# A change to a kernel

A Trainium2 kernel in raw Bass. Each change is traced through the code before it is run; then its result is given, and at the end why.

## The inputs

From the reference program:

~~~python
kernel_name = 'mk_metaformer_d1_conv_nchw128_r2_27ddea'
_drawn_inputs = setup_inputs
def setup_inputs(seed: int=0):
    np.random.seed(seed)
    _w = jnp.asarray
    def _rec_inputs():
        import jax
        import jax.numpy as jnp
        _gk = jax.random.key(seed)
        x = -7.109e-05 + 0.9999 * jax.random.normal(jax.random.fold_in(_gk, 1), (8, 64, 128, 128), jnp.float32)
        return x
    x = _rec_inputs()
    def _L0_conv_setup():
        import jax, jax.numpy as jnp
        import numpy as np
        C = 64
        GROUPS = 8
        EPS = 1e-05
        key = jax.random.key(seed)
        ks = jax.random.split(key, 7)
        x = jax.random.normal(ks[0], (8, C, 128, 128), dtype=jnp.float32)
        gn_w = jax.random.normal(ks[1], (C,), dtype=jnp.float32) * 0.02 + 1.0
        gn_b = jax.random.normal(ks[2], (C,), dtype=jnp.float32) * 0.02
        w1 = jax.random.normal(ks[3], (C, C), dtype=jnp.float32) * (1.0 / np.sqrt(C))
        b1 = jax.random.normal(ks[4], (C,), dtype=jnp.float32) * 0.02
        w2 = jax.random.normal(ks[5], (C, C), dtype=jnp.float32) * (1.0 / np.sqrt(C))
        b2 = jax.random.normal(ks[6], (C,), dtype=jnp.float32) * 0.02
        return {'x': x, 'gn_w': gn_w, 'gn_b': gn_b, 'w1': w1, 'b1': b1, 'w2': w2, 'b2': b2}
    _L0_conv_all = _L0_conv_setup()
    _L0_conv_in = {k: v for k, v in _L0_conv_all.items() if k in ('gn_w', 'gn_b', 'w1', 'b1', 'w2', 'b2')}
    del _L0_conv_all
    def _L0_ffn_setup():
        import jax, jax.numpy as jnp
        import numpy as np
        B, S, D, E, H, O, K = (256, 1024, 64, 32, 256, 64, 8)
        key = jax.random.key(seed)
        k0, k1, k2, k3 = jax.random.split(key, 4)
        x = jax.random.normal(k0, (B, S, D), dtype=jnp.float32)
        gate_w = jax.random.normal(k1, (E, D), dtype=jnp.float32) * (1.0 / np.sqrt(D))
        gate_b = jnp.zeros((E,), dtype=jnp.float32)
        weight1 = jax.random.uniform(k2, (E, D + 1, H), dtype=jnp.float32, minval=-1.0, maxval=1.0) * (1.0 / np.sqrt(D + 1))
        weight2 = jax.random.uniform(k3, (E, H + 1, O), dtype=jnp.float32, minval=-1.0, maxval=1.0) * (1.0 / np.sqrt(H + 1))
        return {'x': x, 'gate_w': gate_w, 'gate_b': gate_b, 'weight1': weight1, 'weight2': weight2}
    _L0_ffn_all = _L0_ffn_setup()
    _L0_ffn_in = {k: v for k, v in _L0_ffn_all.items() if k in ('gate_w', 'gate_b', 'weight1', 'weight2')}
    del _L0_ffn_all
    return {'x': x, 'L0_conv_gn_w': _L0_conv_in['gn_w'], 'L0_conv_gn_b': _L0_conv_in['gn_b'], 'L0_conv_w1': _L0_conv_in['w1'], 'L0_conv_b1': _L0_conv_in['b1'], 'L0_conv_w2': _L0_conv_in['w2'], 'L0_conv_b2': _L0_conv_in['b2'], 'L0_ffn_gate_w': _L0_ffn_in['gate_w'], 'L0_ffn_gate_b': _L0_ffn_in['gate_b'], 'L0_ffn_weight1': _L0_ffn_in['weight1'], 'L0_ffn_weight2': _L0_ffn_in['weight2']}
def setup_inputs(seed=0):
    import zlib
    import numpy as np
    out = dict(_drawn_inputs(seed))
    spreads = {'L0_ffn_gate_b': (0.0, 0.8)}
    factors = {'L0_conv_gn_w': 7.238,
     'L0_conv_gn_b': 8.0,
     'L0_conv_b1': 21.524,
     'L0_conv_b2': 5.331,
     'L0_ffn_gate_w': 8.0,
     'L0_ffn_weight1': 8.0,
     'L0_ffn_weight2': 8.0}
    for name, (base, spread) in spreads.items():
        noise = np.random.default_rng([zlib.crc32(name.encode()), seed]).standard_normal(out[name].shape)
        drawn = base * np.exp(spread * noise) if base else spread * noise
        out[name] = jnp.asarray(drawn.astype(out[name].dtype))
    for name, factor in factors.items():
        out[name] = (out[name] * factor).astype(out[name].dtype)
    return out
~~~

## The kernel

This version passes the check below. Parts that the changes do not touch are left out, as marked.

~~~python
from contextlib import ExitStack
import concourse.bass as bass
from concourse import mybir
F32 = mybir.dt.float32
F32R = mybir.dt.float32r
U32 = mybir.dt.uint32
ALU = mybir.AluOpType
ACT = mybir.ActivationFunctionType
AX = mybir.AxisListType
P = 128
C = 64
HALVES = 2
NB = 8
PIX = 128 * 128
HW = PIX // HALVES
CH = 512
SUB = 256
UN = 2 * CH
NU = HW // UN
NG = NU // 2
NE = 32
K = 8
HID = 256
EPS_C = 1e-6
EPS = 1e-5
GN_GROUP = 8
GATHERS = K * NE // P
PASSES = ((0, 6), (6, 8))
ADDS = ((0, 3), (3, 6), (6, 7), (7, 8))
SCATTERS = tuple((b, g) for b0 in (0, 3) for g in range(2) for b in range(b0, b0 + 3)) + ((6, 0), (7, 0), (6, 1), (7, 1))
PIECES = 4
PIECE = HW // 2 // PIECES
RING = 6
CAND = PIECES * K
MRG = 2 * CAND + PIECES
SQC = 3
C_JOBS = {(0, 0): 0, (0, 1): 1, (0, 2): 2, (1, 0): 3, (2, 0): 4, (2, 1): 5, (2, 2): 6, (3, 0): 7}
S_JOBS = {(4, 0): 0, (4, 1): 1, (4, 2): 2, (5, 0): 3, (5, 1): 4, (5, 2): 5, (6, 0): 6, (6, 1): 7}
L_JOBS = {(1, 1): 0, (1, 2): 1, (3, 1): 2, (3, 2): 3}
E_JOBS = {(7, 1): 0, (7, 2): 1}
M_JOB = (7, 0)
L_UNITS = (0, 1, 4, 5)
VALUES_AT = {1: 0, 2: 1, 3: 2, 4: 3}
PLACES_AT = {2: 0, 3: 1, 4: 2, 5: 3}
EXPLOG_AT = {3: 0, 4: 1, 5: 2, 6: 3}
LATE_ADDS = (6, 7)
DIAGS_AT, PAIR_AT, NORM_AT = (1, 2, 3), (2, 4, 5), (4, 5, 6)
def jobs_of(it):
    p1, tl = it + 1 < NB, 1 <= it <= NB
# ... lines 50 to 61 left out
    return jobs
def job_count(it, kind, k):
    before = sum(len(jobs_of(i)) for i in range(-1, it))
    order = [jobs_of(it)[at] for at in sorted(jobs_of(it))]
    return before + order.index((kind, k)) + 1
def scaled(t, k):
    if t < NB - 1:
        return job_count(t + 1, "L", k)
    return job_count(NB - 1 + k // 2, "E", k)
def mean_count(n, k):
    return k // 2 + 1 if n == 0 else NG + 2 * (n - 1) + k // 4 + 1
def mk_metaformer_kernel(nc, x, gn_w, gn_b, w1T, b1, w2T, b2, gateT, gate_b, e_w1, e_w2, e_b2, *outs):
    ctx = ExitStack()
    with ctx:
        def sb(name, shape, dt=F32):
            return ctx.enter_context(nc.sbuf_tensor(name, shape, dt))
        def banks(name, n=1):
            return ctx.enter_context(nc.psum_tensor(name, [P, n * CH], F32))
        def sem(name):
            return ctx.enter_context(nc.semaphore(name))
        xs = [sb(f"xs{i}", [P, HW]) for i in range(2)]
        us = [sb(f"us{i}", [P, HW]) for i in range(2)]
        lg = sb("lg", [P, RING * PIECE])
        hid = sb("hid", [P, UN])
        tok = [sb(f"tok{i}", [P, HALVES, 8, C]) for i in range(2)]
        sqc = sb("sqc", [P, SQC * UN])
        sqx = sb("sqx", [P, 2 * UN])
        junk = sb("junk", [P, UN], mybir.dt.bfloat16)
        ident = sb("ident", [P, P])
        stat_w = sb("stat_w", [P, 8, 32])
        spread = sb("spread", [P, 16 * 64], F32R)
        second = sb("second", [P, 1])
        gsel = sb("gsel", [P, P])
        w1bd = sb("w1bd", [P, P])
        w1n = [sb(f"w1n{i}", [P, P]) for i in range(2)]
        cen = w1n[1]
        w2bd = sb("w2bd", [P, P])
        gbd = sb("gbd", [P, C])
        gcen = sb("gcen", [P, C])
# ... lines 101 to 105 left out
        rowoff = sb("rowoff", [P, 1])
        hi = sb("hi", [P, SUB], F32R)
        mean_s = sb("mean_s", [P, SUB], F32R)
        rstd_s = sb("rstd_s", [P, SUB], F32R)
        rstd2_s = sb("rstd2_s", [P, SUB], F32R)
        lnv, y0, ta, tb = (sb(n, [P, SUB]) for n in ("lnv", "y0", "ta", "tb"))
# ... lines 112 to 123 left out
        top_i = sb("top_i", [P, CAND], U32)
        top_hi = sb("top_hi", [P, CAND], U32)
# ... lines 126 to 141 left out
        def batches(ap):
            return ap.rearrange("p (b g c) -> p b g c", b=NB, g=GATHERS)
        rows_all = batches(sqc[:, 0:NB * GATHERS * C])
        zs = batches(sqc[:, 2 * CH:2 * CH + NB * GATHERS * C])
        ones = gsel
        ew1 = us[0][0:C + 1, :].rearrange("d (e n) -> d e n", e=NE)
        ew2 = xs[0][:, 0:NE * 2 * C].rearrange("p (e k o) -> p e k o", e=NE, k=2)
        eb2 = gbd[0:NE, :]
        eq = xs[0][:, HW // 2:HW].rearrange("p (b f i) -> p b f i", b=NB, f=GATHERS)
        late = lg[:, 2 * PIECE:4 * PIECE]
        pool_f = late[0:C + 1, 0:NE * NB + 3 * NB]
        zsq = [eq[:, 6:8].rearrange("p b f i -> p (b f i)"), late[:, CH:2 * CH]]
        diags = [eq[:, 7 - p % 2].rearrange("p f i -> p (f i)") for p in range(3)] + [late[:, 2 * CH:3 * CH]]
        hg = us[1][:, 0:4 * CH]
        ht = us[1][:, 4 * CH:5 * CH]
        eot = us[1][:, 5 * CH:7 * CH]
        zc = us[1][:, 7 * CH:9 * CH].rearrange("p (b g c) -> p b g c", b=NB, g=GATHERS)
        id2 = gcen
        eb2t = w1n[0][:, 0:NE]
        bc, cv = banks("bc", 2), banks("cv", 2)
        tl, st1, st2 = banks("tl", 2), banks("st1"), banks("st2")
        lgp, pt = tl[:, 0:CH], tl[:, CH:2 * CH]
        first_banks = [bc, cv]
        bc_of = [bc[:, 0:CH], bc[:, CH:2 * CH]]
        pc, pd = cv[:, 0:CH], cv[:, CH:2 * CH]
        gn_p = bc[:, 0:2]
        gnb_p = bc[:, 2:3]
        mrg_p = bc[:, CH:CH + 4 * MRG]
        h_banks, add_banks = (st1[:], pt, pd, pc), (st1[:], pc)
# ... lines 171 to 173 left out
        bc_filled, bc_used = sem("bc_filled"), sem("bc_used")
# ... lines 175 to 180 left out
        e_done, lcopy_done, t_done, tok_done = (sem(n) for n in ("e_done", "lcopy_done", "t_done", "tok_done"))
# ... lines 182 to 185 left out
        top_steps, top_ready, expl_done, cnd4_ready = (sem(n) for n in ("top_steps", "top_ready", "expl_done", "cnd4_ready"))
# ... lines 187 to 196 left out
        pxr_done, eq_ready, z_done, add_done, row_ready = (
            sem(n) for n in ("pxr_done", "eq_ready", "z_done", "add_done", "row_ready"))
        pex_done, ebias_ready = sem("pex_done"), sem("ebias_ready")
        pool_steps, const_steps = sem("pool_steps"), sem("const_steps")
        x_h = x.rearrange("b c (h m n) -> b h c m n", h=HALVES, m=NG)
        out_ts = [o.rearrange("(h u p t) c -> u p h (t c)", h=HALVES, u=NU, p=P) for o in outs]
        RSTD_STEPS, GN_STEPS, LN2_STEPS, TOP_STEPS, MRG_STEPS = 4, 7, 5, 11, 11
        def unit(buf, u, ring=NU):
            j = u % ring
            return buf[:, UN * j:UN * (j + 1)]
        def half_chunk(buf, u, h, sl):
            return buf[C * h:C * h + C, UN * u + CH * sl:UN * u + CH * sl + CH]
        bc_l = bc[:].rearrange("p (sl i r) -> p i sl r", sl=2, i=2)
        def place(b, i):
            return PIECE * ((PIECES * b + i) % RING)
        def piece(b, i):
            return lg[:, place(b, i):place(b, i) + PIECE]
        def used(eng, it, kind, k):
            eng.wait_ge(bc_used, job_count(it, kind, k))
        def wait(eng, s, value):
            if value > 0:
                eng.wait_ge(s, value)
        class Steps:
            def __init__(self, eng, s, base):
                self.eng, self.sem, self.base, self.n = eng, s, base, 0
            def __call__(self, ins):
                self.n += 1
                ins.then_inc(self.sem, 1)
                self.eng.wait_ge(self.sem, self.base + self.n)
        def newton(link, v, y, a, eps):
            link(nc.vector.scalar_tensor_tensor(out=a, in0=v, scalar=eps, in1=y, op0=ALU.add, op1=ALU.mult))
            link(nc.vector.scalar_tensor_tensor(out=a, in0=a, scalar=-0.5, in1=y, op0=ALU.mult, op1=ALU.mult))
# ... lines 229 to 231 left out
            def load(b, m, slot):
                for h in range(HALVES):
                    sp.dma_start(xs[slot][C * h:C * h + C, 2 * UN * m:2 * UN * (m + 1)], x_h[b, h, :, m, :]).then_inc(x_in[m], 16)
# ... lines 235 to 250 left out
            def load_weights(part):
                e = slice(NE // 8 * part, NE // 8 * (part + 1))
                if part == 0:
                    sp.wait_ge(grp_done, 7 * NG)
                    sp.dma_start(eb2, e_b2).then_inc(ew_in, 16)
                sp.dma_start(ew1[:, e], e_w1[:, e]).then_inc(ew_in, 16)
                sp.dma_start(ew2[:, e], e_w2[:, e]).then_inc(ew_in, 16)
            def store(b, u):
                sp.wait_ge(tok_done, NU * b + u + 1)
                sp.dma_start(out_ts[b][u], tok[u % 2][:].rearrange("p h t c -> p h (t c)")).then_inc(stored[u % 2], 16)
# ... lines 261 to 278 left out
        def _(pe):
            def sum_group(dst, src, m, ring, first):
                for sub in range(2):
                    for w in range(2):
                        for sl in range(2):
                            c, q, col = 2 * w + sl, 2 * m + sub, UN * ((2 * m + w) % ring) + CH * sl + SUB * sub
                            mm = pe.matmul(dst[32 * c:32 * c + 32], stat_w[:, q, :], src[:, col:col + SUB],
                                           start=first and m == 0 and sub == 0, stop=True, skip_group_check=True)
                return mm
            def conv1(b, par, u):
                if u == 0:
                    pe.wait_ge(w1n_ready, 2 * b + 1)
                wait(pe, x1_done, NU * b + u)
                for h, sl in ((0, 0), (1, 1), (0, 1), (1, 0)):
                    r = slice(C * h, C * h + C)
                    mm = pe.matmul(cv[C * sl:C * sl + C, CH * h:CH * h + CH], w1n[par][r, r], half_chunk(us[par], u, h, sl),
                                   start=True, stop=True)
                mm.then_inc(c_done, 1)
            def conv2(b, u):
                pe.wait_ge(h_done, NU * b + u + 1)
                for sl, h in ((0, 0), (1, 1), (0, 1), (1, 0)):
                    r = slice(C * sl, C * sl + C)
                    mm = pe.matmul(cv[C * h:C * h + C, CH * sl:CH * sl + CH], w2bd[r, r], hid[r, CH * h:CH * h + CH],
                                   start=True, stop=True)
                mm.then_inc(d_done, 1)
            def tokens(b, par, u):
                pe.wait_ge(x1_done, NU * b + u + 1)
                wait(pe, tok_done, NU * b + u)
                wait(pe, lcopy_done, NU * b + u)
                for k in range(8):
                    mm = pe.transpose(tl[:, P * k:P * k + P], unit(xs[par], u)[:, k:UN:8], ident[:])
                mm.then_inc(t_done, 1)
            def logits(b, par, u):
                pe.wait_ge(tok_done, NU * b + u + 1)
                for sl in range(2):
                    for sub in range(2):
                        for h in range(2):
                            c, col = 2 * sub + h, UN * u + CH * sl + SUB * sub
                            mm = pe.matmul(lgp[NE * c:NE * c + NE, SUB * sl:SUB * sl + SUB], gcen[:, NE * h:NE * h + NE],
                                           xs[par][:, col:col + SUB], start=True, stop=True)
                mm.then_inc(e_done, 1)
            def x1_sums(b, par, m):
                if m == 0:
                    wait(pe, var2_ready, b)
                if m == 2 and b == NB - 1:
                    pe.wait_ge(var2_ready, NB)
                pe.wait_ge(x1_done, NU * b + 2 * m + 2)
                sum_group(st2[:, 0:SUB], xs[par], m, NU, True)
            def x1_square_sums(b, m):
                pe.wait_ge(sqx_done, NU * b + 2 * m + 2)
                sum_group(st2[:, SUB:2 * SUB], sqx, m, 2, False).then_inc(grp_done, 1)
            def x_sums(n, m):
                if m == 0:
                    wait(pe, rstd_ready, n)
                pe.wait_ge(x_in[m], 32 * (n + 1))
                mm = sum_group(st1[:, 0:SUB], xs[n % 2], m, NU, True)
                if m % 2 == 1:
                    mm.then_inc(sumx_done, 1)
            def first_x_sums(m):
                pe.wait_ge(x_in[m], 32)
                wait(pe, mean_ready, m)
                sum_group(st2[:, 0:SUB], xs[0], m, NU, True).then_inc(sumx_done, 1)
            def xc_square_sums(n, m):
                pe.wait_ge(sqc_done, NU * n + 2 * m + 2)
                sum_group(st1[:, SUB:2 * SUB], sqc, m, SQC, n == 0).then_inc(sumsq_done, 1)
            def spread_at(it, at):
                if at in jobs_of(it):
                    spread_stat(it, *jobs_of(it)[at])
            def spread_stat(it, kind, k):
# ... lines 348 to 362 left out
                if it < 0:
                    out = first_banks[k % 2]
                    wait(pe, bc_used, job_count(it, kind, k) - 2)
                else:
                    wait(pe, bc_used, job_count(it, kind, k) - 1)
                if kind == "M":
                    pe.wait_ge(cnd4_ready, k + 1)
                    if it == NB - 1:
                        pe.wait_ge(eq_ready, 3)
                    pe.matmul(mrg_p, fold[:].rearrange("p g e -> p (g e)"), cnd4[:].rearrange("p r c -> p (r c)"),
                              start=True, stop=True).then_inc(bc_filled, 1)
                    return
                for i in range(2):
                    for sl in range(2):
                        if kind in ("L", "E"):
                            u = L_UNITS[k] + 2 * i
                            c, w = 2 * (u % 2) + sl, 4 * C * (u // 2)
                            weights, stat = spread[32 * c:32 * c + 32, w:w + 4 * C:2], rstd2_s
                        else:
                            c, w = 2 * (k % 2) + sl, 2 * C * (2 * (k // 2) + i)
                            weights, stat = spread[32 * c:32 * c + 32, w:w + 2 * C], mean_s if kind == "C" else rstd_s
                        mm = pe.matmul(out[:, CH * sl + SUB * i:CH * sl + SUB * i + SUB], weights,
                                       stat[32 * c:32 * c + 32, :], start=True, stop=True)
                mm.then_inc(bc_filled, 1)
            def norm_sums(n):
                pe.wait_ge(gnred_ready, 2 * (n + 1))
                if n == 0:
                    pe.wait_ge(const_p, 2)
                    pe.wait_ge(w_in, 16 * 18)
                pe.matmul(gn_p, gsel[:], gs[:], start=True, stop=True).then_inc(gnps_done, 1)
            def norm_bias(n):
                pe.wait_ge(gnbias_ready, n + 1)
                pe.matmul(gnb_p, w1bd[:], gt[:, 7:8], start=True, stop=True).then_inc(gnps_done, 1)
            def step(it, s):
                par, n = it % 2, it + 1
# ... lines 398 to 457 left out
            def pool_rows(b0, b1):
                for b in range(b0, b1):
                    for g in range(GATHERS):
                        mm = pe.matmul(pc[0:C, NE * b:NE * b + NE], zs[:, b, g, :], esel[:],
                                       start=(g == 0), stop=(g == GATHERS - 1))
                mm.then_inc(pool_done, 1)
            def spread_pixels(p):
                pe.wait_ge(diag_ready, p + 1)
                pe.wait_ge(bc_used, job_count(7, "L", 1) if p == 0 else job_count(7, "L", 3) if p < 3 else job_count(8, "M", 7))
                wait(pe, eq_ready, p - 1)
                pe.matmul(bc_of[p % 2], ones[:], diags[p], start=True, stop=True).then_inc(pxr_done, 1)
            pe.wait_ge(const_v, 1)
            prologue()
# ... lines 471 to 474 left out
            def experts_in(p):
                pe.wait_ge(z_ready, p + 1)
                if p == 0:
                    pe.wait_ge(x1_done, NU * NB)
                pool_rows(*PASSES[p])
            def experts_up(p):
                pe.wait_ge(pooled_ready, p + 1)
                if p == 0:
                    pe.wait_ge(ebias_ready, 1)
                    pe.wait_ge(tok_done, NU * NB)
                else:
                    pe.wait_ge(row_ready, 2)
                for e in range(NE):
                    grp, slot = e // 4, e % 4
                    mm = pe.matmul(h_banks[grp // 2][32 * slot:32 * slot + 32, HID * (grp % 2):HID * (grp % 2) + HID],
                                   pool_f[:, NB * e:NB * e + 32], ew1[:, e, :], start=True, stop=True, skip_group_check=True)
                    if e % 8 == 7:
                        mm.then_inc(l1_done, 1)
            def experts_turn(p):
                for i in range(4):
                    pe.wait_ge(gelu_done, 4 * p + i + 1)
                    for k in range(4):
                        mm = pe.transpose(h_banks[i][:, P * k:P * k + P], hg[:, CH * i + P * k:CH * i + P * k + P], ident[:])
                    mm.then_inc(t2_done, 1)
            def experts_down(p):
                pe.wait_ge(ht_ready, 4 * p + 4)
                for e in range(0, NE, 2):
                    for k in range(2):
                        for par in range(2):
                            col = 32 * (2 * (e // 4) + k) + NB * ((e + par) % 4)
                            mm = pe.matmul(pd[C * par:C * par + C, NB * (e // 2):NB * (e // 2) + NB], ew2[:, e + par, k, :],
                                           ht[:, col:col + NB], start=(k == 0), stop=(k == 1), skip_group_check=True)
                mm.then_inc(l2_done, 1)
            def expert_rows(p):
                b0, b1 = PASSES[p]
                pe.wait_ge(eo_ready, p + 1)
                for b in range(b0, b1):
                    mm = pe.matmul(pt[:, C * (b - b0):C * (b - b0) + C], eot[:, P * b:P * b + P], id2[:], start=True, stop=True)
                mm.then_inc(ob_done, 1)
            def add_rows(p):
                pe.wait_ge(z_done, p + 1)
                pe.wait_ge(eq_ready, 3 + p)
                for i in (2 * p, 2 * p + 1):
                    for b in range(*ADDS[i]):
                        for g in range(GATHERS):
                            col = GATHERS * C * (b - ADDS[i][0]) + C * g
                            for f in range(GATHERS):
                                mm = pe.matmul(add_banks[i % 2][:, col:col + C], eq[:, b, f, P * g:P * g + P], zc[:, b, f, :],
                                               start=(f == 0), stop=(f == GATHERS - 1))
                    mm.then_inc(add_done, 1)
# ... lines 525 to 549 left out
        def _(act):
            def rsqrt_start(v, ln, y, eps, ln_done, y_ready, count):
                nc.scalar.activation(ln, v, ACT.Ln, bias=eps).then_inc(ln_done, 1)
                act.wait_ge(ln_done, count)
                nc.scalar.activation(y, ln, ACT.Exp, scale=-0.5).then_inc(y_ready, 1)
            def token_rsqrt(part, b0, b1):
                act.wait_ge(rvar_ready, part + 1)
                n = slice(GATHERS * b0, GATHERS * b1)
                rsqrt_start(tr[:, 1, n], tr[:, 3, n], tr[:, 2, n], 0.0, rln_done, ry_ready, part + 1)
            def relu(b, par, u):
                act.wait_ge(c_done, NU * b + u + 1)
                wait(act, d_done, NU * b + u)
                if u == 0:
                    act.wait_ge(w1n_ready, 2 * (b + 1))
                nc.scalar.activation(hid[:], cv[:], ACT.Relu, bias=b1n[:, par:par + 1]).then_inc(h_done, 1)
            def token_copy(b, u):
                act.wait_ge(t_done, NU * b + u + 1)
                wait(act, stored[u % 2], 16 * ((NU * b + u) // 2))
                nc.scalar.activation(tok[u % 2][:].rearrange("p h t c -> p t h c"),
                                     tl[:].rearrange("p (t h c) -> p t h c", t=8, h=2), ACT.Copy).then_inc(tok_done, 1)
            def logits_copy(b, u):
                act.wait_ge(e_done, NU * b + u + 1)
                i = PIECES * b + u // 2
                if i >= RING:
                    act.wait_ge(expl_done, i - RING + 1)
                col = place(b, u // 2) + CH * (u % 2)
                nc.scalar.activation(lg[:, col:col + CH], lgp, ACT.Copy).then_inc(lcopy_done, 1)
            def square_x1(b, par, u):
                act.wait_ge(x1_done, NU * b + u + 1)
                wait(act, grp_done, NG * b + u // 2)
                nc.scalar.activation(unit(sqx, u, 2), unit(xs[par], u), ACT.Square).then_inc(sqx_done, 1)
            def square_at(it, at):
                if at in jobs_of(it):
                    square_stat(it, *jobs_of(it)[at])
            def square_stat(it, kind, k):
                n = it + 1
                if kind == "C":
                    used(act, it, kind, k)
                    wait(act, sumsq_done, NG * n + (k - 1) // 2 if k >= SQC else NG * n)
                    nc.scalar.activation(unit(sqc, k, SQC), unit(us[n % 2], k), ACT.Square).then_inc(sqc_done, 1)
                if kind == "S":
# ... lines 591 to 596 left out
            def explog(t, i):
                act.wait_ge(top_ready, PIECES * t + i + 1)
                nc.scalar.activation(piece(t, i), piece(t, i), ACT.Exp, bias=nmax[:, i:i + 1],
                                     accum_out=cnd[:, 2 * CAND + i:2 * CAND + i + 1]).then_inc(expl_done, 1)
            def ln2_mean_square(f):
                act.wait_ge(grp_done, NG * (f + 1) if f < NB - 1 else NG * (NB - 1) + 2 * (f - NB + 2))
                nc.scalar.activation(ta[:], st2[:, 0:SUB], ACT.Square).then_inc(msq_done, 1)
            def ln2_rsqrt(t):
                act.wait_ge(var2_ready, t + 1)
                rsqrt_start(v2[:], ta[:], y2[:], 0.0, ln2_done, y2_ready, t + 1)
            def merge_exps(m):
                act.wait_ge(bias_ready, m + 1)
                nc.scalar.activation(tval[:], pick[:, 0:GATHERS], ACT.Exp, bias=gbm[:, 1:2]).then_inc(tval_done, 1)
                nc.scalar.activation(dexp[:], cval[:, 0:4 * CAND:K].rearrange("p (r i) -> p r i", r=4), ACT.Exp,
                                     bias=gbm[:, 1:2]).then_inc(tval_done, 1)
            def ln1_rsqrt(n):
                act.wait_ge(sumsq_done, NG * (n + 1))
                if n == 0:
                    act.wait_ge(const_v, 2)
                nc.scalar.activation(lnv[:], st1[:, SUB:2 * SUB], ACT.Ln, bias=gt[:, 10:11]).then_inc(lnv_done, 1)
                act.wait_ge(lnv_done, n + 1)
                nc.scalar.activation(y0[:], lnv[:], ACT.Exp, scale=-0.5).then_inc(y0_ready, 1)
            def norm_rsqrt(n):
                act.wait_ge(gnv_ready, n + 1)
                rsqrt_start(gt[:, 3:4], gt[:, 8:9], gt[:, 4:5], 0.0, gnln_done, gny_ready, n + 1)
# ... lines 622 to 674 left out
            def gelu(p):
                nc.scalar.preload_act_table_set("gelu_and_others")
                for i in range(4):
                    act.wait_ge(l1_done, 4 * p + i + 1)
                    nc.scalar.activation(hg[:, CH * i:CH * i + CH], h_banks[i], ACT.Gelu).then_inc(gelu_done, 1)
            gelu(0)
            nc.scalar.preload_act_table_set("natural_log_exp_and_others")
# ... lines 682 to 687 left out
        def _(dve):
            def use_at(it, at):
                if at in jobs_of(it):
                    use_spread(it, *jobs_of(it)[at])
            def use_spread(it, kind, k):
                n, t = it + 1, it - 1
                stat = first_banks[k % 2] if it < 0 else bc
                dve.wait_ge(bc_filled, job_count(it, kind, k))
                if kind == "M":
                    m4 = mrg_p.rearrange("p (r c) -> p r c", r=4)
                    nc.vector.tensor_copy(cval[:].rearrange("p (r k) -> p r k", r=4), m4[:, :, 0:CAND])
                    ins = nc.vector.tensor_copy(mrg[:], m4[:, :, CAND:])
                elif kind in ("L", "E"):
                    u = L_UNITS[k]
                    if kind == "E":
                        t = NB - 1
                    dve.wait_ge(lcopy_done, NU * t + u + 3)
                    lt = lg[:, place(t, u // 2):place(t, u // 2) + 2 * PIECE]
                    lt = lt.rearrange("p (i w sl r) -> p w i sl r", i=2, w=2, sl=2)[:, u % 2]
                    ins = nc.vector.tensor_tensor(lt, lt, bc_l, ALU.mult)
                elif kind == "C":
                    ins = nc.vector.tensor_tensor(unit(us[n % 2], k), unit(xs[n % 2], k), stat[:], ALU.subtract)
                else:
                    ins = nc.vector.tensor_tensor_reduce(unit(us[n % 2], k), unit(us[n % 2], k), stat[:], 1.0, 0.0,
                                                         ALU.mult, ALU.add, gsum[:, k:k + 1])
                ins.then_inc(bc_used, 1)
            def x1(b, par, u):
                dve.wait_ge(d_done, NU * b + u + 1)
                dve.wait_ge(s_done, NU * b + u + 1)
                xu = unit(xs[par], u)
                nc.vector.scalar_tensor_tensor(out=xu, in0=cv[:], scalar=vecs[:, 3:4], in1=xu,
                                               op0=ALU.add, op1=ALU.add).then_inc(x1_done, 1)
            def mean(n, k):
                stat, count = st2 if n == 0 else st1, mean_count(n, k)
                link = Steps(dve, mean_steps, count - 1)
                dve.wait_ge(sumx_done, count)
                link(nc.vector.tensor_copy(hi[:], stat[:, 0:SUB]))
                if k > 0:
                    used(dve, n - 1, "C", k - 1)
                nc.vector.scalar_tensor_tensor(out=mean_s[:], in0=hi[:].bitcast(F32), scalar=second[:], in1=stat[:, 0:SUB],
                                               op0=ALU.mult, op1=ALU.add).then_inc(mean_ready, 1)
            def rstd(n):
                link = Steps(dve, rstd_steps, RSTD_STEPS * n)
                dve.wait_ge(y0_ready, n + 1)
                newton(link, st1[:, SUB:2 * SUB], y0[:], tb[:], EPS_C)
                link(nc.vector.scalar_tensor_tensor(out=tb[:], in0=tb[:], scalar=1.5, in1=y0[:], op0=ALU.add, op1=ALU.mult))
                link(nc.vector.tensor_copy(hi[:], tb[:]))
                nc.vector.scalar_tensor_tensor(out=rstd_s[:], in0=hi[:].bitcast(F32), scalar=second[:], in1=tb[:],
                                               op0=ALU.mult, op1=ALU.add).then_inc(rstd_ready, 1)
            def norm_reduce(n):
                used(dve, n - 1, "S", NU - 1)
                nc.vector.tensor_reduce(gs[:, 0:1], gsum[:], AX.X, ALU.add).then_inc(gnred_ready, 1)
                dve.wait_ge(usq_done, NU * (n + 1))
                nc.vector.tensor_reduce(gs[:, 1:2], gsq[:], AX.X, ALU.add).then_inc(gnred_ready, 1)
            gns = Steps(dve, gn_steps, 0)
            def norm_variance(n):
                link = gns
                dve.wait_ge(gnps_done, 2 * n + 1)
                link(nc.vector.tensor_copy(gt[:, 0:2], gn_p))
                link(nc.vector.scalar_tensor_tensor(out=gt[:, 2:3], in0=gt[:, 0:1], scalar=gt[:, 0:1], in1=gt[:, 1:2],
                                                    op0=ALU.mult, op1=ALU.subtract))
                link(nc.vector.tensor_scalar(gt[:, 2:3], gt[:, 2:3], -1.0, EPS, ALU.mult, ALU.add))
                nc.vector.tensor_scalar(gt[:, 3:4], gt[:, 2:3], EPS, None, ALU.max).then_inc(gnv_ready, 1)
            def norm_weights(n):
                nxt, link = n % 2, gns
                dve.wait_ge(gny_ready, n + 1)
                newton(link, gt[:, 3:4], gt[:, 4:5], gt[:, 5:6], 0.0)
                link(nc.vector.scalar_tensor_tensor(out=gt[:, 5:6], in0=gt[:, 5:6], scalar=1.5, in1=gt[:, 4:5],
                                                    op0=ALU.add, op1=ALU.mult))
                link(nc.vector.tensor_tensor(gt[:, 6:7], vecs[:, 0:1], gt[:, 5:6], ALU.mult))
                nc.vector.scalar_tensor_tensor(out=gt[:, 7:8], in0=gt[:, 0:1], scalar=gt[:, 6:7], in1=vecs[:, 1:2],
                                               op0=ALU.mult, op1=ALU.subtract).then_inc(gnbias_ready, 1)
                nc.vector.tensor_scalar(w1n[nxt][:], w1bd[:], gt[:, 6:7], None, ALU.mult).then_inc(w1n_ready, 1)
                assert link.n == GN_STEPS * (n + 1), link.n
            def norm_bias(n):
                nxt = n % 2
                dve.wait_ge(gnps_done, 2 * n + 2)
                nc.vector.tensor_tensor(b1n[:, nxt:nxt + 1], vecs[:, 2:3], gnb_p, ALU.subtract).then_inc(w1n_ready, 1)
            ln2 = Steps(dve, ln2_steps, 0)
            def ln2_variance(f):
                link = ln2
                dve.wait_ge(msq_done, f + 1)
                var = st2[:, SUB:2 * SUB] if f < NB - 1 else v2[:]
                link(nc.vector.scalar_tensor_tensor(out=var, in0=st2[:, SUB:2 * SUB], scalar=EPS, in1=ta[:],
                                                    op0=ALU.add, op1=ALU.subtract))
                nc.vector.tensor_scalar(v2[:], var, EPS, None, ALU.max).then_inc(var2_ready, 1)
            def ln2_rstd(f):
                link = ln2
                dve.wait_ge(y2_ready, f + 1)
                newton(link, v2[:], y2[:], tb[:], 0.0)
                link(nc.vector.scalar_tensor_tensor(out=tb[:], in0=tb[:], scalar=1.5, in1=y2[:], op0=ALU.add, op1=ALU.mult))
                link(nc.vector.tensor_copy(hi[:], tb[:]))
                nc.vector.scalar_tensor_tensor(out=rstd2_s[:], in0=hi[:].bitcast(F32), scalar=second[:], in1=tb[:],
                                               op0=ALU.mult, op1=ALU.add).then_inc(rstd2_ready, 1)
                assert link.n == LN2_STEPS * (f + 1), link.n
            def top_values(t, i):
                link = Steps(dve, top_steps, TOP_STEPS * t + 2 * i)
                for k in range(2 * (i // 2), 2 * (i // 2) + 2):
                    dve.wait_ge(bc_used, scaled(t, k))
                link(nc.vector.max(cnd[:, K * i:K * i + K], piece(t, i)))
            def top_places(t, i):
                link = Steps(dve, top_steps, TOP_STEPS * t + 2 * i + 1)
                link(nc.vector.max_index(top_i[:, K * i:K * i + K], cnd[:, K * i:K * i + K], piece(t, i)))
                nc.vector.tensor_scalar(nmax[:, i:i + 1], cnd[:, K * i:K * i + 1], -1.0, None, ALU.mult).then_inc(top_ready, 1)
            def candidates(t):
                link = Steps(dve, top_steps, TOP_STEPS * t + 2 * PIECES)
                pix = cnd[:, CAND:2 * CAND]
                link(nc.vector.tensor_scalar(top_hi[:], top_i[:], 0xFFFFFF00, None, ALU.bitwise_and))
                link(nc.vector.scalar_tensor_tensor(out=pix, in0=top_i[:], scalar=rowoff[:], in1=top_hi[:],
                                                    op0=ALU.add, op1=ALU.add))
                link(nc.vector.tensor_tensor(pix, pix, pixbase[:], ALU.add))
                assert link.n + 2 * PIECES == TOP_STEPS, link.n
                dve.wait_ge(expl_done, PIECES * (t + 1))
                nc.vector.tensor_tensor(cnd4[:], cnd[:].unsqueeze(1).broadcast_to([P, 4, MRG]),
                                        kmask[:].unsqueeze(2).broadcast_to([P, 4, MRG]), ALU.mult).then_inc(cnd4_ready, 1)
            def merge_pixels(it, m):
                link = Steps(dve, mrg_steps, MRG_STEPS * m)
# ... lines 805 to 822 left out
            def merge_values(m, link):
                dve.wait_ge(tval_done, 2 * (m + 1))
                link(nc.vector.tensor_tensor(djunk[:], dexp[:], mrg[:, :, CAND:], ALU.mult))
                link(nc.vector.tensor_reduce(gbm[:, 2:3], djunk[:].rearrange("p r k -> p (r k)"), AX.X, ALU.add))
                link(nc.vector.reciprocal(gbm[:, 3:4], gbm[:, 2:3]))
                nc.vector.tensor_scalar(tv_all[:, m, :], tval[:], gbm[:, 3:4], None, ALU.mult).then_inc(idx_ready, 1)
                assert link.n == MRG_STEPS, link.n
# ... lines 830 to 878 left out
            def token_norm(part, b0, b1, stages=(0, 1, 2)):
# ... lines 880 to 894 left out
                if 2 in stages:
# ... lines 896 to 898 left out
                    lns(nc.vector.tensor_tensor(ws, rs, tv_all[:, b0:b1].rearrange("p b g -> p (b g)"), ALU.mult))
                    nc.vector.tensor_tensor(zz, zz, ws.unsqueeze(2).broadcast_to(shape), ALU.mult).then_inc(z_ready, 1)
            def diagonals(p):
                dve.wait_ge(idx_ready, 2 * p + 2)
                pairs = px_all[:, 2 * p:2 * p + 2, :].rearrange("p b g -> p (b g)")
                shape = [P, 2 * GATHERS, P]
                nc.vector.tensor_tensor(diags[p].rearrange("p (n i) -> p n i", i=P), ident[:].unsqueeze(1).broadcast_to(shape),
                                        pairs.unsqueeze(2).broadcast_to(shape), ALU.mult).then_inc(diag_ready, 1)
            def equal_pixels(p):
                dve.wait_ge(pxr_done, p + 1)
                for i, b in enumerate((2 * p, 2 * p + 1)):
                    for f in range(GATHERS):
                        ins = nc.vector.tensor_scalar(eq[:, b, f, :], bc_of[p % 2][:, SUB * i:SUB * i + SUB],
                                                      px_all[:, b, f:f + 1], None, ALU.is_equal)
                ins.then_inc(eq_ready, 1)
                dve.wait_ge(eq_ready, p + 1)
            cs = Steps(dve, const_steps, 0)
            nc.vector.memset(w1bd[:], 0.0)
            nc.vector.memset(w2bd[:], 0.0)
            nc.vector.memset(gbd[:], 0.0).then_inc(const_d, 1)
            for r in range(4):
                nc.vector.memset(rowoff[32 * r:32 * r + 32, :], float(SUB * (r // 2) + HW * (r % 2)))
            nc.vector.memset(gt[:, 10:11], EPS_C)
            cs(nc.vector.memset(stat_w[:], 0.0))
            sw = stat_w[:].rearrange("p q m -> p (q m)")
            for h in range(HALVES):
                for d in range(2):
                    ins = nc.vector.memset(sw[C * h:C * h + C, h + 16 * d:h + 16 * d + 34 * 7 + 1:34], 1.0 / C)
            ins.then_inc(const_v, 1)
            dve.wait_ge(const_p, 1)
            for q in range(4):
                r = slice(32 * q, 32 * q + 32)
                lo, up = (ident[r, 32 * q + 16 * i:32 * q + 16 * (i + 1)] for i in range(2))
                nc.vector.tensor_tensor(tb[r, 0:16], lo, up, ALU.add)
                cs(nc.vector.tensor_reduce(tb[r, 16:17], up, AX.X, ALU.add))
            nc.vector.tensor_copy(spread[:].rearrange("p (r y) -> p r y", y=C), tb[:, 0:16].unsqueeze(2).broadcast_to([P, 16, C]))
            nc.vector.tensor_scalar(second[:], tb[:, 16:17], -1.0, None, ALU.mult)
            nc.vector.tensor_reduce(kmask[:], ident[:].rearrange("p (k e) -> p k e", k=4), AX.X, ALU.add)
            cs(nc.vector.tensor_reduce(esel[:], ident[:].rearrange("p (k e) -> p e k", k=4), AX.X, ALU.add))
            nc.vector.tensor_copy(fold[:], esel[:].unsqueeze(1).broadcast_to([P, 4, NE]))
            for i in range(PIECES):
                nc.vector.memset(pixbase[:, K * i:K * i + K], float(2 * PIECE * i))
            cs(nc.vector.memset(cen[:], 0.0))
# ... lines 942 to 950 left out
            dve.wait_ge(const_t, 1)
            nc.vector.tensor_copy(gcen[:], lgp[:, 0:C]).then_inc(const_v, 1)
            rstd(0)
            for k in range(NU):
# ... lines 955 to 963 left out
            def pooled(p):
                b0, b1 = PASSES[p]
                dve.wait_ge(pool_done, p + 1)
                if p == 0:
                    dve.wait_ge(zero_ready, 1)
                else:
                    dve.wait_ge(l1_done, 4)
                nc.vector.tensor_copy(pool_f[0:C, 0:NE * NB].rearrange("c (e b) -> c b e", b=NB)[:, b0:b1],
                                      pc[0:C, 0:NE * NB].rearrange("c (b e) -> c b e", b=NB)[:, b0:b1]).then_inc(pooled_ready, 1)
            def turned(p):
                for i in range(4):
                    dve.wait_ge(t2_done, 4 * p + i + 1)
                    nc.vector.tensor_copy(ht[:, P * i:P * i + P].rearrange("p (a b) -> p a b", b=NB),
                                          h_banks[i].rearrange("p (a r) -> p a r", r=32)[:, :, 0:NB]).then_inc(ht_ready, 1)
# ... lines 978 to 988 left out
            def contributions(p):
                b0, b1 = PASSES[p]
                dve.wait_ge(ob_done, p + 1)
                shape = [P, b1 - b0, GATHERS, C]
                nc.vector.tensor_tensor(zc[:, b0:b1],
                                        pt[:, 0:C * (b1 - b0)].rearrange("p (b c) -> p b c", c=C).unsqueeze(2).broadcast_to(shape),
                                        tv_all[:, b0:b1].unsqueeze(3).broadcast_to(shape), ALU.mult).then_inc(z_done, 1)
            def result_rows(i):
                b0, b1 = ADDS[i]
                dve.wait_ge(add_done, i + 1)
                rv = rows_all[:, b0:b1].rearrange("p b g c -> p (b g c)")
                nc.vector.tensor_tensor(rv, rv, add_banks[i % 2][:, 0:GATHERS * C * (b1 - b0)], ALU.add).then_inc(row_ready, 1)
# ... lines 1001 to 1052 left out
            def gather(b):
                for q in range(2):
                    pool.wait_ge(stored[q], 16 * (NU // 2) * (b + 1))
                pool.wait_ge(idx_out, b + 1)
                for g in range(GATHERS):
                    nc.gpsimd.indirect_dma_start(
                        rows_all[:, b, g, :], None, outs[b],
                        bass.IndirectOffsetOnAxis(ap=idx_all[:, b, g:g + 1], axis=0)).then_inc(rows_in[b >= 6], 16)
            def add(n, k):
                used(pool, n - 1, "S", k)
                if n == 0 and k == 0:
                    pool.wait_ge(w1n_ready, 2)
                if k in LATE_ADDS:
                    pool.wait_ge(x1_done, NU * n + 2)
                xu, su = unit(xs[n % 2], k), unit(us[n % 2], k)
                nc.gpsimd.tensor_tensor(xu, xu, su, ALU.add).then_inc(s_done, 1)
# ... lines 1069 to 1091 left out
def kernel(x, L0_conv_gn_w, L0_conv_gn_b, L0_conv_w1, L0_conv_b1, L0_conv_w2, L0_conv_b2,
# ... lines 1093 to 1097 left out
    ins = {
        "x": np.ascontiguousarray(x).reshape(NB, C, PIX),
        "gn_w": L0_conv_gn_w, "gn_b": L0_conv_gn_b,
        "w1T": np.asarray(L0_conv_w1).T, "b1": L0_conv_b1,
        "w2T": np.asarray(L0_conv_w2).T, "b2": L0_conv_b2,
        "gateT": np.asarray(L0_ffn_gate_w).T, "gate_b": L0_ffn_gate_b,
# ... lines 1104 to 1108 left out
    for name, a in ins.items():
        a = np.ascontiguousarray(a)
        arrays[f"in_{name}"] = a
        args.append(nc.dram_tensor(f"in_{name}", a.shape, mybir.dt.from_np(a.dtype), kind="ExternalInput").ap())
    names = [f"out_rows{b}" for b in range(NB)]
    for name in names:
        args.append(nc.dram_tensor(name, (PIX, C), F32, kind="ExternalOutput").ap())
# ... lines 1116 to 1120 left out
~~~

## The check

Each version is built for the chip and then run in the instruction-level simulator with its race detector on. The run must end, and the outputs must be finite and agree with the reference within bounds. A version can fail by a data race, a semaphore race, a deadlock, NaN or inf, wrong values, a read of memory that it has not written, or a refusal by the build. The simulator fills memory that was never written with NaN and refuses most reads of bytes that still belong to an earlier tile.

## Change 1, to the kernel above

~~~diff
--- before.py
+++ after.py
@@ -30,7 +30,7 @@
 SCATTERS = tuple((b, g) for b0 in (0, 3) for g in range(2) for b in range(b0, b0 + 3)) + ((6, 0), (7, 0), (6, 1), (7, 1))
 PIECES = 4
 PIECE = HW // 2 // PIECES
-RING = 6
+RING = 5
 CAND = PIECES * K
 MRG = 2 * CAND + PIECES
 SQC = 3
@@ -39,7 +39,6 @@
 L_JOBS = {(1, 1): 0, (1, 2): 1, (3, 1): 2, (3, 2): 3}
 E_JOBS = {(7, 1): 0, (7, 2): 1}
 M_JOB = (7, 0)
-L_UNITS = (0, 1, 4, 5)
 VALUES_AT = {1: 0, 2: 1, 3: 2, 4: 3}
 PLACES_AT = {2: 0, 3: 1, 4: 2, 5: 3}
 EXPLOG_AT = {3: 0, 4: 1, 5: 2, 6: 3}
@@ -90,6 +89,7 @@
         ident = sb("ident", [P, P])
         stat_w = sb("stat_w", [P, 8, 32])
         spread = sb("spread", [P, 16 * 64], F32R)
+        spread2 = sb("spread2", [P, PIECES * 2 * P], F32R)
         second = sb("second", [P, 1])
         gsel = sb("gsel", [P, P])
         w1bd = sb("w1bd", [P, P])
@@ -148,10 +148,10 @@
         ew2 = xs[0][:, 0:NE * 2 * C].rearrange("p (e k o) -> p e k o", e=NE, k=2)
         eb2 = gbd[0:NE, :]
         eq = xs[0][:, HW // 2:HW].rearrange("p (b f i) -> p b f i", b=NB, f=GATHERS)
-        late = lg[:, 2 * PIECE:4 * PIECE]
+        late = lg[:, 2 * PIECE:3 * PIECE]
         pool_f = late[0:C + 1, 0:NE * NB + 3 * NB]
-        zsq = [eq[:, 6:8].rearrange("p b f i -> p (b f i)"), late[:, CH:2 * CH]]
-        diags = [eq[:, 7 - p % 2].rearrange("p f i -> p (f i)") for p in range(3)] + [late[:, 2 * CH:3 * CH]]
+        zsq = [eq[:, 6:8].rearrange("p b f i -> p (b f i)"), sqx[:, 0:CH]]
+        diags = [eq[:, 7 - p % 2].rearrange("p f i -> p (f i)") for p in range(3)] + [late[:, CH:2 * CH]]
         hg = us[1][:, 0:4 * CH]
         ht = us[1][:, 4 * CH:5 * CH]
         eot = us[1][:, 5 * CH:7 * CH]
@@ -161,6 +161,7 @@
         bc, cv = banks("bc", 2), banks("cv", 2)
         tl, st1, st2 = banks("tl", 2), banks("st1"), banks("st2")
         lgp, pt = tl[:, 0:CH], tl[:, CH:2 * CH]
+        lg_banks = (lgp, pt)
         first_banks = [bc, cv]
         bc_of = [bc[:, 0:CH], bc[:, CH:2 * CH]]
         pc, pd = cv[:, 0:CH], cv[:, CH:2 * CH]
@@ -200,13 +201,12 @@
         pool_steps, const_steps = sem("pool_steps"), sem("const_steps")
         x_h = x.rearrange("b c (h m n) -> b h c m n", h=HALVES, m=NG)
         out_ts = [o.rearrange("(h u p t) c -> u p h (t c)", h=HALVES, u=NU, p=P) for o in outs]
-        RSTD_STEPS, GN_STEPS, LN2_STEPS, TOP_STEPS, MRG_STEPS = 4, 7, 5, 11, 11
+        RSTD_STEPS, GN_STEPS, LN2_STEPS, TOP_STEPS, MRG_STEPS = 4, 7, 5, 13, 11
         def unit(buf, u, ring=NU):
             j = u % ring
             return buf[:, UN * j:UN * (j + 1)]
         def half_chunk(buf, u, h, sl):
             return buf[C * h:C * h + C, UN * u + CH * sl:UN * u + CH * sl + CH]
-        bc_l = bc[:].rearrange("p (sl i r) -> p i sl r", sl=2, i=2)
         def place(b, i):
             return PIECE * ((PIECES * b + i) % RING)
         def piece(b, i):
@@ -313,9 +313,9 @@
                 for sl in range(2):
                     for sub in range(2):
                         for h in range(2):
-                            c, col = 2 * sub + h, UN * u + CH * sl + SUB * sub
-                            mm = pe.matmul(lgp[NE * c:NE * c + NE, SUB * sl:SUB * sl + SUB], gcen[:, NE * h:NE * h + NE],
-                                           xs[par][:, col:col + SUB], start=True, stop=True)
+                            c, col, r = 2 * sl + sub, UN * u + CH * sl + SUB * sub, slice(C * h, C * h + C)
+                            mm = pe.matmul(lg_banks[h][NE * c:NE * c + NE, 0:SUB], gcen[r, NE * h:NE * h + NE],
+                                           xs[par][r, col:col + SUB], start=True, stop=True)
                 mm.then_inc(e_done, 1)
             def x1_sums(b, par, m):
                 if m == 0:
@@ -372,15 +372,18 @@
                     pe.matmul(mrg_p, fold[:].rearrange("p g e -> p (g e)"), cnd4[:].rearrange("p r c -> p (r c)"),
                               start=True, stop=True).then_inc(bc_filled, 1)
                     return
+                if kind in ("L", "E"):
+                    for h in range(2):
+                        for w in range(2):
+                            r, col = slice(C * w, C * w + C), P * (2 * k + h)
+                            mm = pe.matmul(bc[:, CH * w + SUB * h:CH * w + SUB * h + SUB], spread2[r, col:col + P], rstd2_s[r, :],
+                                           start=True, stop=True)
+                    mm.then_inc(bc_filled, 1)
+                    return
                 for i in range(2):
                     for sl in range(2):
-                        if kind in ("L", "E"):
-                            u = L_UNITS[k] + 2 * i
-                            c, w = 2 * (u % 2) + sl, 4 * C * (u // 2)
-                            weights, stat = spread[32 * c:32 * c + 32, w:w + 4 * C:2], rstd2_s
-                        else:
-                            c, w = 2 * (k % 2) + sl, 2 * C * (2 * (k // 2) + i)
-                            weights, stat = spread[32 * c:32 * c + 32, w:w + 2 * C], mean_s if kind == "C" else rstd_s
+                        c, w = 2 * (k % 2) + sl, 2 * C * (2 * (k // 2) + i)
+                        weights, stat = spread[32 * c:32 * c + 32, w:w + 2 * C], mean_s if kind == "C" else rstd_s
                         mm = pe.matmul(out[:, CH * sl + SUB * i:CH * sl + SUB * i + SUB], weights,
                                        stat[32 * c:32 * c + 32, :], start=True, stop=True)
                 mm.then_inc(bc_filled, 1)
@@ -573,7 +576,8 @@
                 if i >= RING:
                     act.wait_ge(expl_done, i - RING + 1)
                 col = place(b, u // 2) + CH * (u % 2)
-                nc.scalar.activation(lg[:, col:col + CH], lgp, ACT.Copy).then_inc(lcopy_done, 1)
+                nc.scalar.activation(lg[:, col:col + CH].rearrange("p (h r) -> p h r", h=2),
+                                     tl[:].rearrange("p (h r) -> p h r", h=2)[:, :, 0:SUB], ACT.Copy).then_inc(lcopy_done, 1)
             def square_x1(b, par, u):
                 act.wait_ge(x1_done, NU * b + u + 1)
                 wait(act, grp_done, NG * b + u // 2)
@@ -698,13 +702,10 @@
                     nc.vector.tensor_copy(cval[:].rearrange("p (r k) -> p r k", r=4), m4[:, :, 0:CAND])
                     ins = nc.vector.tensor_copy(mrg[:], m4[:, :, CAND:])
                 elif kind in ("L", "E"):
-                    u = L_UNITS[k]
                     if kind == "E":
                         t = NB - 1
-                    dve.wait_ge(lcopy_done, NU * t + u + 3)
-                    lt = lg[:, place(t, u // 2):place(t, u // 2) + 2 * PIECE]
-                    lt = lt.rearrange("p (i w sl r) -> p w i sl r", i=2, w=2, sl=2)[:, u % 2]
-                    ins = nc.vector.tensor_tensor(lt, lt, bc_l, ALU.mult)
+                    dve.wait_ge(lcopy_done, NU * t + 2 * k + 2)
+                    ins = nc.vector.tensor_tensor(piece(t, k), piece(t, k), bc[:], ALU.mult)
                 elif kind == "C":
                     ins = nc.vector.tensor_tensor(unit(us[n % 2], k), unit(xs[n % 2], k), stat[:], ALU.subtract)
                 else:
@@ -782,8 +783,7 @@
                 assert link.n == LN2_STEPS * (f + 1), link.n
             def top_values(t, i):
                 link = Steps(dve, top_steps, TOP_STEPS * t + 2 * i)
-                for k in range(2 * (i // 2), 2 * (i // 2) + 2):
-                    dve.wait_ge(bc_used, scaled(t, k))
+                dve.wait_ge(bc_used, scaled(t, i))
                 link(nc.vector.max(cnd[:, K * i:K * i + K], piece(t, i)))
             def top_places(t, i):
                 link = Steps(dve, top_steps, TOP_STEPS * t + 2 * i + 1)
@@ -792,9 +792,12 @@
             def candidates(t):
                 link = Steps(dve, top_steps, TOP_STEPS * t + 2 * PIECES)
                 pix = cnd[:, CAND:2 * CAND]
-                link(nc.vector.tensor_scalar(top_hi[:], top_i[:], 0xFFFFFF00, None, ALU.bitwise_and))
+                link(nc.vector.tensor_scalar(top_hi[:], top_i[:], 0xFFFFFE00, None, ALU.bitwise_and))
                 link(nc.vector.scalar_tensor_tensor(out=pix, in0=top_i[:], scalar=rowoff[:], in1=top_hi[:],
                                                     op0=ALU.add, op1=ALU.add))
+                link(nc.vector.tensor_scalar(top_hi[:], top_i[:], SUB, None, ALU.bitwise_and))
+                link(nc.vector.scalar_tensor_tensor(out=pix, in0=top_hi[:], scalar=float(HW // SUB - 1), in1=pix,
+                                                    op0=ALU.mult, op1=ALU.add))
                 link(nc.vector.tensor_tensor(pix, pix, pixbase[:], ALU.add))
                 assert link.n + 2 * PIECES == TOP_STEPS, link.n
                 dve.wait_ge(expl_done, PIECES * (t + 1))
@@ -917,7 +920,7 @@
             nc.vector.memset(w2bd[:], 0.0)
             nc.vector.memset(gbd[:], 0.0).then_inc(const_d, 1)
             for r in range(4):
-                nc.vector.memset(rowoff[32 * r:32 * r + 32, :], float(SUB * (r // 2) + HW * (r % 2)))
+                nc.vector.memset(rowoff[32 * r:32 * r + 32, :], float(SUB * r))
             nc.vector.memset(gt[:, 10:11], EPS_C)
             cs(nc.vector.memset(stat_w[:], 0.0))
             sw = stat_w[:].rearrange("p q m -> p (q m)")
@@ -932,6 +935,13 @@
                 nc.vector.tensor_tensor(tb[r, 0:16], lo, up, ALU.add)
                 cs(nc.vector.tensor_reduce(tb[r, 16:17], up, AX.X, ALU.add))
             nc.vector.tensor_copy(spread[:].rearrange("p (r y) -> p r y", y=C), tb[:, 0:16].unsqueeze(2).broadcast_to([P, 16, C]))
+            for q in range(4):
+                r = slice(32 * q, 32 * q + 32)
+                for k in range(PIECES):
+                    both = spread2[r, 2 * P * k:2 * P * (k + 1)].rearrange("p (h sl b e) -> p sl h b e", h=2, sl=2, b=2)
+                    picked = tb[r, 4 * k:4 * k + 4].rearrange("p (b h) -> p h b", b=2).unsqueeze(3).broadcast_to([32, 2, 2, NE])
+                    nc.vector.tensor_copy(both[:, q % 2], picked)
+                    nc.vector.tensor_scalar(both[:, 1 - q % 2], picked, 0.0, None, ALU.mult)
             nc.vector.tensor_scalar(second[:], tb[:, 16:17], -1.0, None, ALU.mult)
             nc.vector.tensor_reduce(kmask[:], ident[:].rearrange("p (k e) -> p k e", k=4), AX.X, ALU.add)
             cs(nc.vector.tensor_reduce(esel[:], ident[:].rearrange("p (k e) -> p e k", k=4), AX.X, ALU.add))
~~~

### Trace

1. Diff, in order.
 - `RING` 6→5, so `lg` is 5 pieces. `L_UNITS` is removed.
 - New `spread2` [P, 1024] F32R.
 - `late` is lg slot 2 only; `zsq[1]` moves to `sqx[:, 0:CH]`; `diags[3]` moves to `late[:, CH:2*CH]`.
 - `lg_banks=(lgp, pt)`, both banks of `tl`. `TOP_STEPS` 13. `bc_l` is removed.
 - `logits`: K=64 per half, one bank per half.
 - `spread_stat` L/E: four K=64 matmuls into `bc`.
 - `logits_copy` reads both `tl` banks.
 - `use_spread` L/E: one piece per job, wait `2*k+2`.
 - `top_values`: a single wait.
 - `candidates`: new mask, two more steps. `rowoff` is 256*r.
 - Setup fills `spread2`.

2. Space. `lg` loses 1024 fp32, 4096 bytes per partition; `spread2` adds 1024 four-byte elements, 4096 bytes. Net growth is 0.

3. Logit layout. `c = 2*sl+sub` gives partitions 32c..32c+31; half h goes to bank h of `tl`, columns 0:256. Are the operands right with half the rows? The old call used all 128 rows of `gcen[:, NE*h:...]` and still selected half h, so the other half's rows there are zero; `gcen[r, ...]` with r=64h..64h+63 keeps the nonzero block. Rows 0-63 write bank 0 and rows 64-127 write bank 1. The Trainium skill (PSUM) warns of two row tiles writing one bank at once; here each row tile has its own.

4. The copy puts unit u at `CH*(u%2)`, with h at 256h. Position in a piece is 512w+256h+r. The source slice [P,2,256] matches the destination view [P,2,256]. `tokens` waits `lcopy_done` NU*b+u before rewriting `tl`, and `logits` waits `tok_done` NU*b+u+1, after which `token_copy` has read both banks. Bank 1 is protected inside the loop.

5. Statistic layout. `stat_w` has stride 34, so q sets row 2q+h (and +16). The stat for unit 2m+w, sl, sub, h sits at partition 32(2w+sl)+4m+2sub+h. `tb[:, j]` is one where row%16 = j. For block q, `both[:, q%2]` takes sl=q%2, and `picked` takes j=4k+2b+h. Output partition is 64sl+32b+e, equal to 32c+e. Case k=1,h=1,b=1: j=7, which is m=1,q=3,h=1: 2*3+1=7. The other sl block gets zeros. Middle and last trips: k=2 columns 512:768, k=3 columns 768:1024, j 12..15. All 1024 columns are written on all four quadrants.

6. Matmuls: `bc[:, CH*w+SUB*h ...]` with rows 64w..64w+63: w=0 in bank 0, w=1 in bank 1, again one row tile per bank. Both operands are F32R. Result order w,h,r equals the piece order, so `piece*bc[:]` is [P,1024] by [P,1024], with one tensor input from PSUM.

7. Setup order. Is `tb` complete when read? Each `cs(reduce)` waits on the last write of its quadrant, and the `tensor_tensor` lies ahead of that reduce on the same engine. The views have three free dimensions, 2,2,32. The later `cs(...)` completions stand between these reads and `rstd(0)` rewriting `tb`, and the later `const_v` increment follows the writes to `spread2`.

8. Pixels. True pixel = 8192h+2048i+1024w+256c+r. `top_i`=512w+256h+r. Mask 0xFFFFFE00 gives 512w; adding rowoff 256c gives 1024w+256h+r+256c. Mask 256 gives 256h, times 31 adds 7936h, total 8192h. `pixbase` adds 2048i. Values stay below 2^14, exact in fp32. Each new step is linked, so `top_hi` is rewritten only after its reader finished. Steps: 8+5=13, matching the assert.

9. Counts. L0..L3 wait 2,4,6,8 units against 3,4,7,8 before, so none waits longer. E0, E1 wait 58 and 60. Piece k of batch 7 for k=0,1 needs groups m=0,1, which the f=7 pass (`grp_done` 30) covers; `scaled` uses `k//2` to place E2, E3 with the second pass. `top_values(t,i)` needs only job i now, because one job scales the whole piece.

10. Ring. Piece index n overwrites n-5 after `expl_done` n-4. n=5 (batch 1, units 2,3) needs piece 0 of batch 0, exponentiated at step 3 of `it`=1. n=6 needs piece 1 at step 4; n=7 needs piece 2 at step 5; n=31 needs piece 26. Could ACT reach `logits_copy(1,2)` before `explog(0,0)` and block itself? With the old ring, unit 4 needed the step-3 explog. The placement is in the omitted ACT lines. L3 at step 3 waits for unit 7 of the previous batch, which is consistent with copies trailing by some steps, so unit 2 would fall at step 3 or later. No printed line shows a cycle.

11. Late region. Batch 7 is indices 28..31, slots 3,4,0,1. Slot 2 last holds piece 27 of batch 6, so it is outside the live batch. Before, `late` held pieces 26 and 27, so its old guard had to cover 27 as well; the guard behind `zero_ready` is omitted. `pool_f` takes columns 0:280 and `diags[3]` takes 512:1024, disjoint. `zsq[1]` in `sqx`: batches 6 and 7 are normalised after M7, which depends on E3, on the second variance and on `grp_done` 32, the last reader of `sqx`.

12. Tail of `pt`. `experts_up(0)` writes `pt` after `tok_done` 64, but the last `logits_copy` now reads `pt` and signals `lcopy_done` 64. Does anything order them? `experts_up` also waits `pooled_ready`, from DVE `pooled(0)`. `pooled` is defined after the DVE step loop. The E3 use waits `lcopy_done, NU*7+8`=64; if E3 precedes `pooled(0)` on DVE, the chain closes. The call order is in omitted lines. The shape (loop, then expert functions; `jobs_of` reaching it=8) favours that order, without proving it. This corrects step 4, which covered only the loop.

13. Weighing. Layout, arithmetic, step counts and bank separation all agree. Two exposures remain, both in omitted lines: the ACT order of copy against explog with a shorter ring, and the last `tl` bank 1 read against `experts_up(0)`. The riskiest new access is that `pt` read, apparently closed by the E3 wait on `lcopy_done` followed by `pooled_ready`. The forecast is a pass, with a race on `pt` as the leading alternative.

Verdict before the run: it passes the check (chance of passing: 66 in 100).

### Result

The version failed with a data race.

~~~text
PsumBankConflict: PSUM bank conflict (core 0): Activation READ(tl) and the earlier PE WRITE(tl) both use PSUM bank 5, partitions 0-31, and nothing orders them: the earlier instruction is PE instruction #3242 and engine Activation is only synchronized with PE instructions through #3233.
Prior Instruction I-4396 :  PE Matmult out=[dt.float32@tl_set+512:[[1024, 32], [1, 256]]] in=[dt.float32@us0_set+2048:[[8192, 65], [1, 256]], dt.float32@lg_set+2112:[[5120, 65], [1, 32]]] start_tensor_calc=True stop_tensor_calc=True tile_size=(128, 32) tile_position=(0, 0) 
Current Instruction I-6043 : ACT Activation wait:S[expl_done]>=27 out=[dt.float32@lg_set+1536:[[5120, 128], [1, 512]]] in=[dt.float32@tl_set:[[1024, 128], [512, 2], [1, 256]], 0, 1, 0] func=ActivationFunctionType.Copy  update:S[lcopy_done]++1
~~~

## Trying a fix

Step 12 found it. `expl_done`>=27 and destination 1536 identify `logits_copy(7, 7)`; `tl_set+512` with `lg_set+2112` identifies `experts_up(0)` at e=8, #3242. The hoped-for E3 chain does not order them. The repair must make `experts_up(0)` await `lcopy_done` 64.

~~~diff
--- before.py
+++ after.py
@@ -485,5 +485,5 @@
                 if p == 0:
                     pe.wait_ge(ebias_ready, 1)
-                    pe.wait_ge(tok_done, NU * NB)
+                    pe.wait_ge(lcopy_done, NU * NB)
                 else:
                     pe.wait_ge(row_ready, 2)
~~~

The last copy now ends before expert matmuls enter `pt`; its own chain already includes `tok_done` 64. A deadlock is unlikely: ACT reaches the copy synchronised only through #3233, so it needs neither #3242 nor, apparently, `l1_done`. No space or count changes. The remaining risk is the omitted guard of `late`, whose slot 2 now last holds piece 27 and would need `expl_done` 28, or another hidden tail fault. Chance of passing: 77 in 100.

The patched version passed the check.

The pass confirms that waiting for `lcopy_done` 64 orders the last copy before the expert writes, though the patched version was not run on a chip. The patch cures the fault and keeps the whole change. The new wait also holds e = 0 to 7, which write `st1` and not `pt`. The try's view that the copy needs no `l1_done` rested in part on left-out ACT lines; the run ended, so no deadlock was met. The forecast's worry about the guard of `late` rested on left-out lines; the run reported nothing there.

## Why change 1 failed

The rule is that a TensorE write to a PSUM bank must be ordered, by a wait or by a chain of waits, after every earlier ScalarE or VectorE read of that bank on the same partitions. In the passing kernel `logits` and `logits_copy` used only `lgp`, so `token_copy` was the last reader of `pt` before the experts and `tok_done` 64 was enough. The change puts half of the logits in `pt`, so `logits_copy(7, 7)` reads that bank after `tok_done` 64, and `experts_up(0)` still waited only for `tok_done` 64.

The Trainium skill (PSUM) says that a TensorE write and a ScalarE read on one bank and quadrant at once raise a collision with wrong data, so a chip is exposed. An early expert write could also replace logits not yet copied (not run).

The trace in hindsight. Step 12 is the one that failed. It found the exact pair, then closed it with "if E3 precedes `pooled(0)` on DVE, the chain closes", leaning on the order of definitions for the order of calls. The run shows that `pooled_ready` did not carry the order. Step 13 repeats the error with "apparently closed by the E3 wait".

The printed code did not settle the order. In the passing kernel E3 already waited `lcopy_done` 56 + 5 + 3 = 64, which implies `tok_done` 64. If E3 always came before `pooled(0)`, the line `pe.wait_ge(tok_done, NU * NB)` would have been redundant. Its presence does not settle whether `pooled_ready` can come earlier. The patched version changes just that line.

Step 11 also states as fact that batches 6 and 7 are normalised after M7, though no printed line shows that call. Step 10's placement of unit 2 at step 3 or later is likewise an inference; the runs met neither as a failure.

To carry over. When a change gives a PSUM bank a later reader, check that every later writer of that bank, aliases such as `pt` and `h_banks` included, is ordered after the new reader, by a wait on its semaphore or by a chain that the code shows. An existing wait that an assumed chain would make redundant is at most a hint, not a proof, that the chain does not hold.
